# A change to a kernel

A Trainium2 kernel in raw Bass. Each change is traced through the code before it is run; then its result is given, and at the end why.

## The inputs

From the reference program:

~~~python
kernel_name = 'mk_early_fusion_d1_tok_img512_r4_22b54b'
~~~

The reference program's inputs, by name, type and shape:

~~~text
x: float32 [8, 3, 112, 112]
txt: float32 [8, 128, 128]
L0_tok_W_patch: float32 [768, 128]
L0_tok_b_patch: float32 [128]
L0_tok_pos_embed: float32 [1, 49, 128]
L0_tok_W_coord: float32 [128, 8]
L0_tok_b_coord: float32 [8]
L0_tok_W_spinor: float32 [128, 4]
L0_tok_b_spinor: float32 [4]
L0_tok_W_embed: float32 [8, 128]
L0_tok_b_embed: float32 [128]
L0_tok_ln_gamma: float32 [128]
L0_tok_ln_beta: float32 [128]
L0_tok_W_out: float32 [128, 128]
L0_tok_b_out: float32 [128]
L0_attn_W_qkv: float32 [128, 384]
L0_attn_b_qkv: float32 [384]
L0_attn_W_out: float32 [128, 128]
L0_attn_b_out: float32 [128]
L0_attn_decay_logits: float32 [8]
L0_attn_ln_g: float32 [128]
L0_attn_ln_b: float32 [128]
L0_ffn_attn_w: float32 [128, 1]
L0_ffn_attn_b: float32 [1]
L0_ffn_gate_w: float32 [128, 8]
L0_ffn_gate_b: float32 [8]
L0_ffn_w1: float32 [8, 128, 512]
L0_ffn_b1: float32 [8, 512]
L0_ffn_w2: float32 [8, 512, 128]
L0_ffn_b2: float32 [8, 128]
~~~

## The kernel

This version passes the check below. Parts that the changes do not touch are left out, as marked.

~~~python
from contextlib import ExitStack
import numpy as np
import concourse.bass as bass
from concourse import mybir
F32 = mybir.dt.float32
BF16 = mybir.dt.bfloat16
I32 = mybir.dt.int32
U32 = mybir.dt.uint32
ALU = mybir.AluOpType
ACT = mybir.ActivationFunctionType
AX_X = mybir.AxisListType.X
BATCH, CHANNELS, IMAGE, PATCH = 8, 3, 112, 16
GRID = IMAGE // PATCH
PATCHES = GRID * GRID
PATCH_DIM = CHANNELS * PATCH * PATCH
PATCH_CHUNKS = PATCH_DIM // 128
SPLIT = PATCH_CHUNKS // 2
TEXT = 128
D = 128
COORDS, SPINOR = 8, 4
SPINOR_AT = 32
SEQ = PATCHES + TEXT
COLS = BATCH * SEQ
TOK_COLS = BATCH * PATCHES
TOK_HALF = TOK_COLS // 2
# ... lines 26 to 30 left out
PER = 2
GROUPS = BATCH // PER
GC = PER * SEQ
# ... lines 34 to 40 left out
TEXT_A, TEXT_B, IMG_A, IMG_B = range(4)
SET_COLS = (BATCH // 2 * TEXT, BATCH // 2 * TEXT, TOK_HALF, TOK_HALF)
SET_AT = [sum(SET_COLS[:n]) for n in range(5)]
# ... lines 44 to 50 left out
AT = {}
# ... lines 52 to 57 left out
CODES = SPINOR_AT + SPINOR
W1_AT, W2_AT, B1_AT, B2_AT = 0, HIDDEN, 2 * HIDDEN, 2 * HIDDEN + HID_CHUNKS
EXPERT_COLS = B2_AT + 1
def build(nc, patches, text, w_patch, params, experts, out):
    ctx = ExitStack()
    with ctx:
        def sb(name, shape, dt=F32):
            return ctx.enter_context(nc.sbuf_tensor(name, shape, dt))
        def sem(name):
            return ctx.enter_context(nc.semaphore(name))
        prm = sb("prm", [128, LOADED_COLS])
        mean_tab = sb("mean_tab", [128, 128])
        spinor_tab = sb("spinor_tab", [CODES, 128])
        position = sb("position", [128, SEQ])
        patch_in = sb("patch_in", [128, 2, PATCH_CHUNKS, TOK_HALF])
        patch_w = sb("patch_w", [128, PATCH_CHUNKS, D])
        expert_w = sb("expert_w", [128, EXPERTS, EXPERT_COLS])
        x_tok = sb("x_tok", [128, 2, TOK_HALF])
        coord_spin = sb("coord_spin", [128, 2, TOK_HALF])
        manifold, x_enh, tok_sq, tok_log, tok_rstd, tok_n = [patch_in[:, :, n, :] for n in range(PATCH_CHUNKS)]
        h = sb("h", [128, COLS])
        h_beta = sb("h_beta", [128, COLS])
        xn = sb("xn", [128, COLS])
# ... lines 81 to 85 left out
        den_log = [sb(f"den_log{n}", [128, GC]) for n in range(2)]
        rden = sb("rden", [128, COLS])
        att = sb("att", [128, COLS])
        sq1 = sb("sq1", [128, SET_AT[-1]])
        rstd1 = sb("rstd1", [128, SET_AT[-1]])
        q_exp = sb("q_exp", [128, SET_AT[-1]])
# ... lines 92 to 95 left out
        bias_v2 = sb("bias_v2", [128, 2 * D])
        decay_q = sb("decay_q", [128, SEQ])
        decay_pair = sb("decay_pair", [128, 2, SEQ])
        decay_k = sb("decay_k", [128, SEQ])
        ones = sb("ones", [128, SEQ])
# ... lines 101 to 106 stand in the diff
        euler = sb("euler", [PER, EXPERTS])
        v_all = [sb(f"v_all{p}", [128, 2 * HEADS, 2 * HEAD]) for p in range(2)]
# ... lines 109 to 115 stand in the diff
        pool_prod = sb("pool_prod", [128, 2, SEQ])
        score_neg_max = sb("score_neg_max", [128, BATCH])
        score_bias = sb("score_bias", [128, BATCH])
        exp_sum = sb("exp_sum", [128, BATCH])
# ... lines 120 to 140 left out
        ps = ctx.enter_context(nc.psum_tensor("ps", [128, 8 * BANK], F32))
        def P(name):
            at, n = AT[name]
            return prm[:, at:at + n]
        def bank(k, n=GC, rows=slice(0, 128), at=0):
            return ps[rows, k * BANK + at:k * BANK + at + n]
        def gcols(t, g):
            return t[:, g * GC:(g + 1) * GC]
# ... lines 149 to 166 left out
        SPREAD_BANKS = (3, POST_Y, 3, 3)
        GATES_AT = (GATE_AT, GATE_AT, GATE_AT, SPREAD_AT)
        SPREADS_AT = (SPREAD_AT, SPREAD_AT, SPREAD_AT, SPREAD_AT + 2 * PER * TOP)
# ... lines 170 to 178 left out
        def set_view(t, s):
            half = s % 2
            by_batch = t[:, :].rearrange("p (b l) -> p b l", b=BATCH)[:, half * BATCH // 2:(half + 1) * BATCH // 2, :]
            return by_batch[:, :, 0:PATCHES] if s >= IMG_A else by_batch[:, :, PATCHES:SEQ]
        def shaped(flat):
            return flat.rearrange("p (b l) -> p b l", b=BATCH // 2)
# ... lines 185 to 188 left out
        def hid_place(u, c):
            return bank(HID_BANKS[hid_set(u)][c // 2], SEQ, at=(c % 2) * SEQ)
        def out_place(u):
            if u < 2:
                return bank(POST_Y, SEQ, at=u * SEQ)
            return bank(OUT_BANKS[u % 2], SEQ)
        def set_bank(s, which):
            if s == IMG_B:
                return tok_bank(1, which % 2)
            return bank(SET_BANKS[s][which], SET_COLS[s])
        def dense(t, s):
            return t[:, SET_AT[s]:SET_AT[s + 1]]
        def set_decay(t, s):
            part = t[:, 0:PATCHES] if s >= IMG_A else t[:, PATCHES:SEQ]
            return part.unsqueeze(1).to_broadcast([128, BATCH // 2, part.shape[1]])
        def tok_bank(a, which, rows=slice(0, 128)):
# ... lines 205 to 210 stand in the diff
        position_ready = sem("position_ready")
        early_params_loaded = sem("early_params_loaded")
        patches_loaded = [[sem(f"patches_loaded{n}_{c}") for c in range(2)] for n in range(2)]
        params_loaded = sem("params_loaded")
# ... lines 215 to 233 left out
        ln1_centered = [sem(f"ln1_centered{n}") for n in range(4)]
        ln1_squared = [sem(f"ln1_squared{n}") for n in range(4)]
# ... lines 236 to 239 left out
        q_parts_ready = [sem(f"q_parts_ready{n}") for n in range(4)]
        k_done = [sem(f"k_done{n}") for n in range(4)]
        k_parts_ready = [sem(f"k_parts_ready{n}") for n in range(4)]
        setup_vec = sem("setup_vec")
# ... lines 244 to 250 stand in the diff
        tok_log_ready = sem("tok_log_ready")
        tok_rstd_ready = sem("tok_rstd_ready")
        den_done = sem("den_done")
        den_log_ready = sem("den_log_ready")
# ... lines 255 to 273 left out
        eo_ready = sem("eo_ready")
        v_zeroed = sem("v_zeroed")
        w_out_step = sem("w_out_step")
        v_done = sem("v_done")
# ... lines 278 to 286 stand in the diff
        ln1_normed = [sem(f"ln1_normed{n}") for n in range(4)]
        h_beta_ready = sem("h_beta_ready")
        v_ready = sem("v_ready")
        mask_scores_done = sem("mask_scores_done")
# ... lines 291 to 314 left out
        def _(sp):
# ... lines 316 to 318 left out
            sp.dma_start(prm[:, 0:EARLY_COLS], params[:, 0:EARLY_COLS]).then_inc(early_params_loaded, 16)
            sp.dma_start(prm[:, EARLY_COLS:MID_COLS], params[:, EARLY_COLS:MID_COLS]).then_inc(mid_params_loaded, 16)
# ... lines 321 to 326 left out
            with sp.Fori(0, BATCH) as b:
                at = sp.snap(b * SEQ)
                added = sp.snap(b * TOP + TOP)
                sp.wait_ge(acc_ready, added)
                sp.dma_start(out[:, bass.ds(at, SEQ)], out_sb[:, bass.ds(at, SEQ)]).then_inc(out_stored, 16)
            sp.wait_ge(out_stored, 16 * BATCH)
        @block.gpsimd
        def _(pool):
# ... lines 335 to 337 left out
            nc.gpsimd.tensor_copy(mask_all[:, 0:2 * SEQ].rearrange("p (r l) -> p r l", r=2)[:, :, 0:LO],
                                  P("causal").unsqueeze(1).to_broadcast([128, 2, LO])).then_inc(masks_ready, 1)
            nc.gpsimd.tensor_scalar(mask_all[:, 2 * SEQ:PAIR_COLS].rearrange("p (r l) -> p r l", r=2),
                                    P("causal")[:, LO - HI:LO].unsqueeze(1).to_broadcast([128, 2, HI]),
                                    P("causal")[:, LO - HI - 1:LO - HI], None, ALU.subtract).then_inc(masks_ready, 1)
            nc.gpsimd.tensor_copy(bias_v2[:].rearrange("p (n c) -> p n c", n=2),
                                  P("bias_v").unsqueeze(1).to_broadcast([128, 2, D])).then_inc(bias_v_ready, 1)
            def decay_keys(s):
                pool.wait_ge(k_elu_ready[s], 1)
                nc.gpsimd.tensor_tensor(set_view(k_dec, s), set_view(k_seq, s), set_decay(decay_k, s),
                                        ALU.mult).then_inc(k_dec_ready[s], 1)
            def multiply_sums(g):
                pool.wait_ge(q_elu_ready[TEXT_A + g // 2], 1)
                pool.wait_ge(q_elu_ready[IMG_A + g // 2], 1)
                pool.wait_ge(k_sum_ready, PER * (g + 1))
                nc.gpsimd.tensor_tensor(gcols(qk_sum, g), gcols(q_seq, g), gcols(k_sum, g),
                                        ALU.mult).then_inc(qk_sum_ready, 1)
            def add_beta(a):
                half = slice(a * COLS // 2, (a + 1) * COLS // 2)
                pool.wait_ge(text_loaded[a], 16)
                pool.wait_ge(tok_in_h, a + 1)
                nc.gpsimd.tensor_scalar(h_beta[:, half], h[:, half], P("attn_beta"), None, ALU.add)\
                    .then_inc(h_beta_ready, 1)
            def mask_copies(b):
# ... lines 362 to 367 left out
                nc.gpsimd.tensor_tensor(pair[:, :, HIGH_AT:PAIR_COLS], pair[:, :, HIGH_AT:PAIR_COLS],
                                        mask_all[:, HIGH_AT:PAIR_COLS].unsqueeze(1)
                                        .to_broadcast([128, 2, 2 * HI]), ALU.mult).then_inc(late_masked, 1)
# ... lines 371 to 418 left out
        def _(act):
# ... lines 420 to 422 left out
            nc.scalar.dma_start(set_view(h, TEXT_A), text[:, 0:BATCH // 2, :]).then_inc(text_loaded[0], 16)
            nc.scalar.dma_start(set_view(h, TEXT_B), text[:, BATCH // 2:BATCH, :]).then_inc(text_loaded[1], 16)
            nc.scalar.preload_act_table_set("natural_log_exp_and_others")
            act.wait_ge(early_params_loaded, 16)
# ... lines 427 to 433 stand in the diff
                    .then_inc(ln1_log[s], 1)
            def rstd_of_set(s):
                act.wait_ge(ln1_log[s], 1)
                nc.scalar.activation(dense(rstd1, s), dense(sq1, s), ACT.Exp, scale=-0.5)\
                    .then_inc(ln1_rstd_ready[s], 1)
            def q_exponent(s):
                act.wait_ge(q_done[s], 1)
                if s == IMG_B:
                    act.wait_ge(k_done[s], 1)
                nc.scalar.activation(dense(q_exp, s), set_bank(s, 2), ACT.Exp, bias=P("b_q"))\
                    .then_inc(q_parts_ready[s], 1)
            def q_positive(s):
                nc.scalar.activation(set_view(q_seq, s), shaped(set_bank(s, 2)), ACT.Relu, bias=P("b_q"))\
# ... lines 447 to 450 left out
            def k_parts(s):
                act.wait_ge(k_done[s], 1)
                nc.scalar.activation(dense(k_exp, s), set_bank(s, 3), ACT.Exp, bias=P("b_k"))\
                    .then_inc(k_parts_ready[s], 1)
                nc.scalar.activation(set_view(k_seq, s), shaped(set_bank(s, 3)), ACT.Relu, bias=P("b_k"))\
# ... lines 456 to 465 left out
            def spinor_square(a):
                rows = slice(SPINOR_AT, SPINOR_AT + SPINOR)
                act.wait_ge(coords_done, a + 1)
# ... lines 469 to 481 stand in the diff
                    .then_inc(tok_log_ready, 1)
                act.wait_ge(tok_log_ready, a + 1)
                nc.scalar.activation(tok_rstd[:, a, :], tok_log[:, a, :], ACT.Exp, scale=-0.5)\
                    .then_inc(tok_rstd_ready, 1)
            def copy_late(b):
                act.wait_ge(copy_scores_done, b + 1)
                nc.scalar.activation(s_all[b % 2][:, 2:4, :], score_banks(1), ACT.Identity).then_inc(copied, 1)
            def den_reciprocal(g):
                act.wait_ge(den_done, g + 1)
                nc.scalar.activation(den_log[g % 2][:], bank(VALUE), ACT.Ln, bias=eps_col[:, 1:2],
# ... lines 492 to 496 left out
            def square_out(g):
                act.wait_ge(out_done, g + 1)
                nc.scalar.activation(sq2[:, g % 2, :], bank(post_x(g)), ACT.Square, bias=out_stat[:, 3:4])\
                    .then_inc(out_squared, 1)
            def rstd_out(g):
                act.wait_ge(out_var_done, g + 1)
                nc.scalar.activation(sq2[:, g % 2, :], bank(out_var_bank(g)), ACT.Ln, bias=eps_col[:, 0:1])\
# ... lines 504 to 507 left out
            def square_h1(g):
                act.wait_ge(h1_centered, g + 1)
                nc.scalar.activation(sq2[:, g % 2, :], bank(post_y(g)), ACT.Square).then_inc(h1_squared, 1)
            def rstd_h1(g):
                act.wait_ge(h1_var_done, g + 1)
                nc.scalar.activation(sq2[:, g % 2, :], bank(h1_var_bank(g)), ACT.Ln, bias=eps_col[:, 0:1])\
# ... lines 514 to 517 left out
            def exp_pool(g):
                act.wait_ge(score_bias_ready, g + 1)
                for b in (PER * g, PER * g + 1):
                    raw = bcols(pool_exp, b) if g == GROUPS - 1 else bank(post_x(g), SEQ, at=(b % PER) * SEQ)
                    nc.scalar.activation(bcols(pool_exp, b), raw, ACT.Exp, bias=score_bias[:, b:b + 1],
                                         accum_out=exp_sum[:, b:b + 1]).then_inc(pool_exp_ready, 1)
            def gelu_hidden(u):
                if u >= 3:
                    act.wait_ge(down_done, u - 2)
                for c in range(HID_CHUNKS):
                    if c % 2 == 0:
                        act.wait_ge(up_done, u * 2 + (c // 2 + 1))
                    nc.scalar.activation(hid[u % 3][:, c, :], hid_place(u, c), ACT.Gelu,
                                         bias=w_fix[u % 8][:, B1_AT + c:B1_AT + c + 1]).then_inc(hid_ready, 1)
            def gelu_out(u):
# ... lines 533 to 535 left out
                nc.scalar.activation(eo[u % 2], out_place(u), ACT.Gelu,
                                     bias=w_fix[u % 8][:, B2_AT:B2_AT + 1]).then_inc(eo_ready, 1)
            def exp_gate(g):
                act.wait_ge(gate_shift_ready, g + 1)
                nc.scalar.activation(gl[:, g, 2, :], gl[:, g, 0, :], ACT.Exp, bias=gl[:, g, 1, 0:1],
                                     accum_out=gl[:, g, 1, 1:2]).then_inc(gate_exp_ready, 1)
# ... lines 542 to 548 stand in the diff
            tok_rstds(0)
            rstd_of_set(TEXT_A)
            q_exponent(TEXT_A)
            square_of_set(IMG_A)
            spinor_square(1)
            q_positive(TEXT_A)
            log_of_set(IMG_A)
            rstd_of_set(IMG_A)
# ... lines 557 to 563 stand in the diff
            log_of_set(TEXT_B)
            tok_rstds(1)
            rstd_of_set(TEXT_B)
            copy_late(1)
            den_reciprocal(0)
            square_of_set(IMG_B)
            q_parts(TEXT_B)
            log_of_set(IMG_B)
            rstd_of_set(IMG_B)
# ... lines 573 to 575 left out
            q_parts(IMG_B)
            k_parts(IMG_B)
# ... lines 578 to 628 left out
        def _(dve):
# ... lines 630 to 632 left out
            dve.memset(coord_spin[:], 0.0).then_inc(setup_vec, 1)
            dve.memset(mean_tab[:], 1.0 / D).then_inc(tables_ready, 1)
            dve.memset(spinor_tab[:], 0.0).then_inc(tables_ready, 1)
            dve.wait_ge(tables_ready, 2)
            dve.memset(spinor_tab[SPINOR_AT:CODES, :], 1.0).then_inc(tables_ready, 1)
            dve.wait_ge(setup_vec, 3)
            dve.tensor_tensor_scan(position[:], ones[:], ones[:], -1.0, ALU.mult, ALU.add).then_inc(position_ready, 1)
# ... lines 640 to 643 left out
            dve.tensor_scalar(lam[:, 1:2], lam[:, 0:1], 1.0, None, ALU.add).then_inc(setup_vec, 1)
# ... lines 645 to 647 left out
            dve.tensor_scalar(lam[:, 3:4], lam[:, 2:3], 0.01, 0.99, ALU.mult, ALU.add).then_inc(setup_vec, 1)
            def projection_weights():
                dve.wait_ge(params_loaded, 16)
                dve.reduce_sum(out_stat[:, 0:1], P("attn_out"), axis=AX_X).then_inc(w_out_step, 1)
                dve.tensor_scalar(pool_w128[:], ones[:, 0:128], P("pool_w"), None, ALU.mult).then_inc(w_out_step, 1)
                dve.wait_ge(w_out_step, 2)
                dve.tensor_scalar(out_stat[:, 1:2], out_stat[:, 0:1], 1.0 / D, None, ALU.mult)\
                    .then_inc(w_out_step, 1)
                dve.wait_ge(w_out_step, 3)
                dve.tensor_scalar(w_out_c[:], P("attn_out"), out_stat[:, 1:2], None, ALU.subtract)\
                    .then_inc(w_out_step, 1)
            def projection_bias():
                dve.wait_ge(v_done, 1)
                dve.tensor_tensor(out_stat[:, 3:4], P("b_attn_out"), bank(VALUE, 1, at=2 * D), ALU.subtract)\
                    .then_inc(w_out_step, 1)
            def decay_tables():
                dve.wait_ge(decay_ready, 2)
                dve.wait_ge(pair_mask_ready, 1)
                for r in range(2):
                    dve.tensor_scalar(decay_pair[:, r, :], decay_q[:], pair_mask[:, r:r + 1], float(HEAD) ** -0.5,
                                      ALU.mult, ALU.mult).then_inc(pair_decay_ready, 1)
            def pair_masks():
                dve.wait_ge(early_params_loaded, 16)
                dve.tensor_reduce(pair_mask[:], P("head_mask").rearrange("p (j r) -> p r j", r=2), axis=AX_X,
                                  op=ALU.add).then_inc(pair_mask_ready, 1)
            def add_positions(a):
                dve.wait_ge(early_params_loaded, 16)
                dve.wait_ge(embed_done, a + 1)
                dve.scalar_tensor_tensor(out=shaped(x_tok[:, a, :]), in0=shaped(tok_bank(a, 0)), scalar=P("b_patch"),
                                         in1=P("pos").unsqueeze(1).to_broadcast([128, BATCH // 2, PATCHES]),
                                         op0=ALU.add, op1=ALU.add).then_inc(x_ready, 1)
            def coordinates(a):
                dve.wait_ge(coords_done, a + 1)
# ... lines 681 to 707 stand in the diff
                                         in1=set_view(q_seq, s), op0=ALU.min, op1=ALU.add).then_inc(q_elu_ready[s], 1)
            def pair_queries(s):
                at, n = (0, PATCHES) if s >= IMG_A else (PATCHES, TEXT)
                shape = [128, 2, BATCH // 2, n]
# ... lines 712 to 715 left out
                dve.tensor_tensor(pairs[:, :, half * BATCH // 2:(half + 1) * BATCH // 2, at:at + n],
                                  set_view(q_seq, s).unsqueeze(1).to_broadcast(shape),
                                  decay_pair[:, :, at:at + n].unsqueeze(2).to_broadcast(shape),
                                  ALU.mult).then_inc(q_pair_ready[s], 1)
            def elu_k(s):
                dve.wait_ge(k_parts_ready[s], 2)
                dve.scalar_tensor_tensor(out=set_view(k_seq, s), in0=shaped(dense(k_exp, s)), scalar=1.0,
                                         in1=set_view(k_seq, s), op0=ALU.min, op1=ALU.add).then_inc(k_elu_ready[s], 1)
            def decay_keys(s):
                dve.wait_ge(k_elu_ready[s], 1)
                dve.tensor_tensor(set_view(k_dec, s), set_view(k_seq, s), set_decay(decay_k, s),
                                  ALU.mult).then_inc(k_dec_ready[s], 1)
            def running_sums(b):
                dve.wait_ge(k_elu_ready[TEXT_A + b // 4], 1)
                dve.wait_ge(k_elu_ready[IMG_A + b // 4], 1)
                dve.tensor_tensor_scan(bcols(k_sum, b), lam[:, 3:4].to_broadcast([128, SEQ]), bcols(k_seq, b), 0.0,
                                       ALU.mult, ALU.add).then_inc(k_sum_ready, 1)
            def add_value_bias(b):
# ... lines 734 to 739 left out
                dve.tensor_tensor(halves, bank(VALUE, 2 * D).rearrange("p (j r c) -> p j r c", r=2, c=HEAD),
                                  bias_v2[:].rearrange("p (j r c) -> p j r c", r=2, c=HEAD),
                                  ALU.add).then_inc(v_ready, 1)
            def mask(b):
# ... lines 744 to 746 left out
                dve.tensor_tensor(s_all[b % 2][:, 0:2, :], score_banks(0),
                                  mask_all[:].unsqueeze(1).to_broadcast([128, 2, PAIR_COLS]),
                                  ALU.mult).then_inc(masked, 1)
            def divide(b):
                dve.wait_ge(rden_ready, b // PER + 1)
                dve.wait_ge(av_done, b + 1)
                dve.tensor_tensor(bcols(att, b), bank(AV, SEQ), bcols(rden, b), ALU.mult).then_inc(att_ready, 1)
            def residual(g):
# ... lines 755 to 757 left out
                dve.scalar_tensor_tensor(out=bank(post_x(g)), in0=bank(post_x(g)), scalar=out_stat[:, 3:4],
                                         in1=rstd2[:, g % 2, :], op0=ALU.add, op1=ALU.mult).then_inc(out_mul, 1)
                dve.wait_ge(h_beta_ready, g // 2 + 1)
                dve.wait_ge(out_mul, g + 1)
                dve.scalar_tensor_tensor(out=gcols(h1, g), in0=bank(post_x(g)), scalar=P("attn_gamma"),
                                         in1=gcols(h_beta, g), op0=ALU.mult, op1=ALU.add).then_inc(h1_ready, 1)
            def normalize_h1(g):
                dve.wait_ge(h1_rstd_ready, g + 1)
                dve.tensor_tensor(gcols(xn3, g), bank(post_y(g)), rstd2[:, g % 2, :], ALU.mult).then_inc(h1_normed, 1)
# ... lines 767 to 777 left out
            def score_shifts(g):
# ... lines 779 to 785 left out
                dve.tensor_reduce(score_neg_max[:, two], raw.rearrange("p (b l) -> p b l", b=PER),
                                  axis=AX_X, op=ALU.max, negate=True).then_inc(score_max_ready, 1)
                dve.wait_ge(score_max_ready, g + 1)
                dve.scalar_tensor_tensor(out=score_bias[:, two], in0=score_neg_max[:, two], scalar=P("pool_b"),
                                         in1=P("pool_b").to_broadcast([128, PER]), op0=ALU.subtract,
                                         op1=ALU.add).then_inc(score_bias_ready, 1)
# ... lines 792 to 802 left out
            def gate_logits(g):
                dve.wait_ge(gate_done, g + 1 if g < 2 else GROUPS)
                dve.tensor_tensor(gl[:, g, 0, :], bank(GATE_BANKS[g], EXPERTS, slice(0, PER), at=GATES_AT[g]),
                                  P("bias_gate")[0:PER, :], ALU.add).then_inc(gate_logits_ready, 1)
# ... lines 807 to 809 left out
            def gate_top(*groups):
# ... lines 811 to 815 left out
                for g in groups:
                    dve.wait_ge(gate_step[g], 1)
                    dve.tensor_tensor(gl[:, g, 3, :], gl[:, g, 2, :], gl[:, g, 1, 2:3].to_broadcast([PER, EXPERTS]),
                                      ALU.mult).then_inc(gate_step[g], 1)
# ... lines 820 to 832 left out
                for g in groups:
                    dve.wait_ge(gate_step[g], 7)
                    dve.tensor_tensor(gate_cat[:, g, 0, :], gl[:, g, 4, 0:TOP],
                                      gl[:, g, 1, 4:5].to_broadcast([PER, TOP]), ALU.mult)\
                        .then_inc(gate_step[g], 1)
                for g in groups:
                    dve.wait_ge(gate_step[g], 8)
                    for kind in range(2):
                        dve.tensor_tensor(gate_rows[:, g, kind, :].rearrange("p (b s) -> p b s", s=TOP),
                                          P("diag")[0:PER, 0:PER * TOP].rearrange("p (b s) -> p b s", s=TOP),
                                          gate_cat[:, g, kind, :].unsqueeze(1).to_broadcast([PER, PER, TOP]),
                                          ALU.mult).then_inc(gate_rows_ready, 1)
            def shift_gates(g):
                dve.wait_ge(gate_shift_ready, g + 1)
                dve.tensor_tensor(gl[:, g, 4, :], gl[:, g, 0, :], gl[:, g, 1, 0:1].to_broadcast([PER, EXPERTS]),
                                  ALU.add).then_inc(gates_shifted, 1)
            def sum_gates(g):
                dve.wait_ge(gate_exp_ready, g + 1)
                dve.reduce_sum(gl[:, g, 1, 1:2], gl[:, g, 2, :], axis=AX_X).then_inc(gates_summed, 1)
            def keep_gates(g):
                n = PER * TOP
                dve.wait_ge(gate_bcast_done, g + 1 if g < 2 else GROUPS)
                src, at = SPREAD_BANKS[g], SPREADS_AT[g]
                dve.tensor_copy(gate_all[:, g * n:(g + 1) * n], bank(src, n, at=at)).then_inc(gates_ready, 1)
                dve.tensor_copy(expert_of[:, g * n:(g + 1) * n], bank(src, n, slice(0, 1), at=at + n))\
                    .then_inc(gates_ready, 1)
            last = GROUPS - 1
            def combine(b):
                u = 2 * b
                dve.wait_ge(eo_ready, u + 1)
                dve.scalar_tensor_tensor(out=acc, in0=eo[0], scalar=gate_all[:, u:u + 1], in1=bcols(h1, b),
                                         op0=ALU.mult, op1=ALU.add).then_inc(acc_ready, 1)
            def combine_last(b):
# ... lines 866 to 868 left out
                dve.scalar_tensor_tensor(out=bcols(out_sb, b), in0=eo[1], scalar=gate_all[:, u:u + 1], in1=acc,
                                         op0=ALU.mult, op1=ALU.add).then_inc(acc_ready, 1)
                dve.wait_ge(acc_ready, u + 1)
# ... lines 872 to 877 stand in the diff
            tok_normalize(0)
            normalize_set(TEXT_A)
            add_positions(1)
            tokens_out(0)
            coordinates(1)
            elu_q(TEXT_A)
            normalize_set(IMG_A)
            pair_queries(TEXT_A)
            elu_k(TEXT_A)
            elu_q(IMG_A)
            elu_k(IMG_A)
            pair_queries(IMG_A)
            decay_keys(TEXT_A)
            decay_keys(IMG_A)
# ... lines 892 to 909 left out
            normalize_set(IMG_B)
# ... lines 911 to 914 left out
            elu_k(IMG_B)
            elu_q(IMG_B)
            decay_keys(IMG_B)
            pair_queries(IMG_B)
# ... lines 919 to 984 left out
        def _(pe):
            def mm(*args, **kw):
                return nc.tensor.matmul(*args, **kw)
            qkv = P("qkv")
            center = P("center")
            mean = mean_tab[:]
            def keep_warm(products, at):
                for _ in range(products):
                    mm(bank(at, SEQ), ones[:, 0:128], ones[:], start=True, stop=True)
            def embed(a, first, end):
                for c in range(first, end):
# ... lines 996 to 998 left out
                    last = mm(tok_bank(a, 0), patch_w[:, c, :], patch_in[:, a, c, :], start=(c == 0),
# ... lines 1000 to 1002 left out
            def coordinates(a):
                if a == 0:
                    pe.wait_ge(early_params_loaded, 16)
                pe.wait_ge(x_ready, a + 1)
                mm(tok_bank(a, 1, slice(0, CODES)), P("coord_spinor"), x_tok[:, a, :], start=True, stop=True)\
                    .then_inc(coords_done, 1)
            def manifolds(a):
                if a == 0:
# ... lines 1011 to 1042 stand in the diff
                    pe.wait_ge(mid_params_loaded, 16)
                pe.wait_ge(ln1_normed[s], 1)
                mm(set_bank(s, 2), qkv[:, 0:D], set_view(xn, s), start=True, stop=True).then_inc(q_done[s], 1)
            def project_k(s):
                pe.wait_ge(ln1_normed[s], 1)
                if s == TEXT_B:
                    pe.wait_ge(q_parts_ready[TEXT_B], 2)
                mm(set_bank(s, 3), qkv[:, D:2 * D], set_view(xn, s), start=True, stop=True).then_inc(k_done[s], 1)
            pe.wait_ge(setup_vec, 1)
            keep_warm(WARM_UPS, POST_Y)
            def denominators(g):
                pe.wait_ge(qk_sum_ready, g + 1)
                pe.wait_ge(v_ready, (2, 3, 5, 7)[g])
                mm(bank(VALUE), P("block_ones"), gcols(qk_sum, g), start=True, stop=True).then_inc(den_done, 1)
            def values(b):
# ... lines 1058 to 1066 left out
                at = b * SEQ
                mm(bank(VALUE, D), xn[:, at:at + LO], qkv[:, 2 * D:3 * D], start=True, stop=True)
                if b == 0:
                    mm(bank(VALUE, 1, at=2 * D), mean, P("b_attn_out"), start=True, stop=True)
                mm(bank(VALUE, D, at=D), xn[:, at + HI:at + SEQ], qkv[:, 2 * D:3 * D], start=True, stop=True)\
                    .then_inc(v_done, 1)
            def scores(b):
                at = b * SEQ
                if b % 4 == 0:
                    pe.wait_ge(q_pair_ready[TEXT_A + b // 4], 1)
                    pe.wait_ge(q_pair_ready[IMG_A + b // 4], 1)
                    pe.wait_ge(k_dec_ready[TEXT_A + b // 4], 1)
                    pe.wait_ge(k_dec_ready[IMG_A + b // 4], 1)
# ... lines 1080 to 1084 left out
                for j in range(PAIRS):
                    mm(bank(j, 2 * SEQ), k_dec[row_group(j), at:at + LO], q_pair[row_group(j), :, at:at + SEQ],
# ... lines 1087 to 1110 left out
            def project_out(g):
                pe.wait_ge(att_ready, PER * (g + 1))
                if g == 0:
                    pe.wait_ge(k_parts_ready[IMG_B], 2)
                elif g < GROUPS - 1:
                    pe.wait_ge(h1_normed, g)
                mm(bank(post_x(g)), w_out_c[:], gcols(att, g), start=True, stop=True).then_inc(out_done, 1)
            def variance_out(g):
# ... lines 1119 to 1123 left out
                mm(bank(out_var_bank(g)), mean, sq2[:, g % 2, :], start=True, stop=True).then_inc(out_var_done, 1)
            def center_h1(g):
# ... lines 1126 to 1128 left out
                mm(bank(post_y(g)), center, gcols(h1, g), start=True, stop=True).then_inc(h1_centered, 1)
            def variance_h1(g):
# ... lines 1131 to 1133 left out
                mm(bank(h1_var_bank(g)), mean, sq2[:, g % 2, :], start=True, stop=True).then_inc(h1_var_done, 1)
# ... lines 1135 to 1139 left out
            def pool_scores(g):
                pe.wait_ge(h1_normed, g + 1)
                mm(bank(post_x(g)), pool_w128[:], gcols(xn3, g), start=True, stop=True).then_inc(score_done, 1)
            def gates(g):
# ... lines 1144 to 1150 left out
                if g == 0:
                    mm(bank(VALUE, 1, at=SPREAD_AT), center, P("pool_w"), start=True, stop=True)\
                        .then_inc(pool_wc_done, 1)
                mm(bank(GATE_BANKS[g], EXPERTS, slice(0, PER), at=GATES_AT[g]), pooled[:, PER * g:PER * g + PER], P("gate"),
                   start=True, stop=True).then_inc(gate_done, 1)
            def spread_gates(g):
# ... lines 1157 to 1163 left out
                mm(bank(SPREAD_BANKS[g], 2 * PER * TOP, at=SPREADS_AT[g]), ones[0:PER, 0:128],
# ... lines 1165 to 1167 left out
            def up(u):
# ... lines 1169 to 1178 left out
                for c in range(HID_CHUNKS):
                    product = mm(hid_place(u, c), w_fix[u % 8][:, W1_AT + 128 * c:W1_AT + 128 * (c + 1)],
                                 bcols(xn3, u // TOP), start=True, stop=True)
                    if c % 2:
                        product.then_inc(up_done, 1)
            def down(u):
# ... lines 1185 to 1191 left out
                for c in range(HID_CHUNKS):
                    product = mm(out_place(u), w_fix[u % 8][:, W2_AT + 128 * c:W2_AT + 128 * (c + 1)],
                                 hid[u % 3][:, c, :], start=(c == 0), stop=(c == HID_CHUNKS - 1))
                product.then_inc(down_done, 1)
# ... lines 1196 to 1212 stand in the diff
            project_q(IMG_A)
            project_k(IMG_A)
            manifolds(1)
# ... lines 1216 to 1226 left out
            center_set(IMG_B)
            values(2)
            variance_set(IMG_B)
# ... lines 1230 to 1233 left out
            project_q(IMG_B)
            project_k(IMG_B)
# ... lines 1236 to 1300 left out
def _param_array(t):
    prm = np.zeros((128, PARAM_COLS), np.float32)
    def put(name, a, row=0):
        at, n = AT[name]
# ... lines 1305 to 1307 left out
    at, _ = AT["coord_spinor"]
# ... lines 1309 to 1345 left out
def kernel(**inputs):
# ... lines 1347 to 1363 left out
    args = [nc.dram_tensor(k, a.shape, mybir.dt.from_np(a.dtype), kind="ExternalInput").ap()
# ... lines 1365 to 1369 left out
~~~

## The check

Each version is built for the chip and then run in the instruction-level simulator with its race detector on. The run must end, and the outputs must be finite and agree with the reference within bounds. A version can fail by a data race, a semaphore race, a deadlock, NaN or inf, wrong values, a read of memory that it has not written, or a refusal by the build. The simulator fills memory that was never written with NaN and refuses most reads of bytes that still belong to an earlier tile. The race detector takes semaphore waits and drains, with what follows from them, as order. Queue order serves between TensorE's matmuls and transposes, except in the row-tile case below; on another engine it does not order a compute instruction's write after an earlier compute instruction's read, whatever the distance. It also counts as data races, when nothing orders them, two engines on one PSUM bank and 32-partition quadrant, reads included; two matmuls from different row tiles of one tiling mode into one bank and quadrant; and two Pool instructions in which different Q7 cores both read or both write the same 16 partitions, the cores being counted from each operand's start partition. A wait on an engine's compute instruction covers its earlier compute instructions. Most reads of SBUF or PSUM bytes last written under another tensor's name are refused, padding included.

## Change 1, to the kernel above

~~~diff
--- before.py
+++ after.py
@@ -101,6 +101,9 @@
         lam = sb("lam", [128, 8])
         w_out_c = sb("w_out_c", [128, D])
         out_stat = sb("out_stat", [128, 4])
+        tok_w = sb("tok_w", [128, D])
+        tok_wc = sb("tok_wc", [128, D])
+        tok_stat = sb("tok_stat", [128, 4])
         pool_w128 = sb("pool_w128", [128, 128])
         pool_wc128 = sb("pool_wc128", [128, 128])
         eps_col = sb("eps_col", [128, 2])
@@ -109,7 +112,6 @@
         s_all = [sb(f"s_all{p}", [128, HEADS // 2, PAIR_COLS]) for p in range(2)]
         sq2 = sq1[:, 0:2 * GC].rearrange("p (n c) -> p n c", n=2)
         rstd2 = rstd1[:, 0:2 * GC].rearrange("p (n c) -> p n c", n=2)
-        attn_x = q_exp[:, 0:2 * GC].rearrange("p (n c) -> p n c", n=2)
         h1 = q_seq
         xn3 = k_sum
         pool_exp = qk_sum
@@ -205,6 +207,11 @@
             if a == 0:
                 return bank(which, TOK_HALF, rows)
             return bank(POST_X, TOK_HALF, rows, at=which * TOK_HALF)
+        TOK_CENTER, TOK_BIAS = 2, 3
+        def center_bank(a):
+            return bank(TOK_CENTER, TOK_HALF) if a == 0 else tok_bank(1, 0)
+        def out_bank(a):
+            return bank(TOK_BIAS, TOK_HALF) if a == 0 else tok_bank(1, 1)
         patch_w_loaded = [sem(f"patch_w_loaded{n}") for n in range(2)]
         mid_params_loaded = sem("mid_params_loaded")
         tables_ready = sem("tables_ready")
@@ -244,7 +251,9 @@
         coords_done = sem("coords_done")
         spinor_ready = sem("spinor_ready")
         manifold_done = sem("manifold_done")
-        manifold_ready = sem("manifold_ready")
+        spinor_sum_ready = sem("spinor_sum_ready")
+        tok_weight_step = sem("tok_weight_step")
+        tok_bias_done = sem("tok_bias_done")
         tok_centered = sem("tok_centered")
         tok_squared = sem("tok_squared")
         tok_var_done = sem("tok_var_done")
@@ -278,9 +287,7 @@
         embed_done = sem("embed_done")
         x_ready = sem("x_ready")
         coords_ready = sem("coords_ready")
-        enh_mul = sem("enh_mul")
         enh_ready = sem("enh_ready")
-        tok_mul = sem("tok_mul")
         tok_normed = sem("tok_normed")
         tok_out_done = sem("tok_out_done")
         tok_in_h = sem("tok_in_h")
@@ -427,7 +434,12 @@
             nc.scalar.activation(lam[:, 0:1], P("decay"), ACT.Exp, scale=-1.0).then_inc(setup_act, 1)
             def square_of_set(s):
                 act.wait_ge(ln1_centered[s], 1)
-                nc.scalar.activation(dense(sq1, s), set_bank(s, 0), ACT.Square).then_inc(ln1_squared[s], 1)
+                if s >= IMG_A:
+                    act.wait_ge(tok_weight_step, 6)
+                    nc.scalar.activation(dense(sq1, s), set_bank(s, 0), ACT.Square, bias=tok_stat[:, 3:4])\
+                        .then_inc(ln1_squared[s], 1)
+                else:
+                    nc.scalar.activation(dense(sq1, s), set_bank(s, 0), ACT.Square).then_inc(ln1_squared[s], 1)
             def log_of_set(s):
                 act.wait_ge(ln1_var_done[s], 1)
                 nc.scalar.activation(dense(sq1, s), set_bank(s, 1), ACT.Ln, bias=eps_col[:, 0:1])\
@@ -469,13 +481,12 @@
                 act.wait_ge(setup_vec, 4)
                 nc.scalar.activation(coord_spin[rows, a, :], tok_bank(a, 1, rows), ACT.Square,
                                      bias=P("b_coord_spinor")[rows, :]).then_inc(spinor_ready, 1)
-            def manifold_bias(a):
-                act.wait_ge(manifold_done, a + 1)
-                nc.scalar.activation(manifold[:, a, :], tok_bank(a, 0), ACT.Identity, bias=P("b_embed"))\
-                    .then_inc(manifold_ready, 1)
+            def spinor_sum(a):
+                act.wait_ge(manifold_done, (1, 3)[a])
+                nc.scalar.activation(manifold[:, a, :], tok_bank(a, 1), ACT.Identity).then_inc(spinor_sum_ready, 1)
             def tok_square(a):
                 act.wait_ge(tok_centered, a + 1)
-                nc.scalar.activation(tok_sq[:, a, :], tok_bank(a, 0), ACT.Square).then_inc(tok_squared, 1)
+                nc.scalar.activation(tok_sq[:, a, :], center_bank(a), ACT.Square).then_inc(tok_squared, 1)
             def tok_rstds(a):
                 act.wait_ge(tok_var_done, a + 1)
                 nc.scalar.activation(tok_log[:, a, :], tok_bank(a, 1), ACT.Ln, bias=eps_col[:, 0:1])\
@@ -542,7 +553,7 @@
             last = GROUPS - 1
             spinor_square(0)
             decays()
-            manifold_bias(0)
+            spinor_sum(0)
             square_of_set(TEXT_A)
             tok_square(0)
             log_of_set(TEXT_A)
@@ -557,7 +568,7 @@
             k_parts(TEXT_A)
             q_parts(IMG_A)
             k_parts(IMG_A)
-            manifold_bias(1)
+            spinor_sum(1)
             square_of_set(TEXT_B)
             tok_square(1)
             copy_late(0)
@@ -681,27 +692,55 @@
                 dve.tensor_scalar(coord_spin[0:COORDS, a, :], tok_bank(a, 1, slice(0, COORDS)),
                                   P("b_coord_spinor")[0:COORDS, :], None, ALU.add).then_inc(coords_ready, 1)
             def enhance(a):
-                dve.wait_ge(manifold_ready, a + 1)
-                dve.tensor_tensor(manifold[:, a, :], manifold[:, a, :], tok_bank(a, 1), ALU.mult)\
-                    .then_inc(enh_mul, 1)
-                dve.wait_ge(enh_mul, a + 1)
-                dve.tensor_tensor(x_enh[:, a, :], manifold[:, a, :], x_tok[:, a, :], ALU.add)\
-                    .then_inc(enh_ready, 1)
+                dve.wait_ge(spinor_sum_ready, a + 1)
+                dve.wait_ge(manifold_done, a + 2)
+                if a == 0:
+                    dve.scalar_tensor_tensor(out=x_enh[:, a, :], in0=tok_bank(a, 0), scalar=P("b_embed"),
+                                             in1=manifold[:, a, :], op0=ALU.add, op1=ALU.mult).then_inc(enh_ready, 1)
+                else:
+                    dve.scalar_tensor_tensor(out=manifold[:, a, :], in0=tok_bank(a, 0), scalar=P("b_embed"),
+                                             in1=manifold[:, a, :], op0=ALU.add, op1=ALU.mult).then_inc(enh_ready, 1)
+                    dve.wait_ge(enh_ready, 2)
+                    dve.tensor_tensor(x_enh[:, a, :], manifold[:, a, :], x_tok[:, a, :], ALU.add)\
+                        .then_inc(enh_ready, 1)
+            def token_weights():
+                dve.wait_ge(mid_params_loaded, 16)
+                dve.tensor_scalar(tok_w[:], P("tok_out"), P("tok_gamma"), None, ALU.mult).then_inc(tok_weight_step, 1)
+                dve.wait_ge(tok_weight_step, 1)
+                dve.reduce_sum(tok_stat[:, 0:1], tok_w[:], axis=AX_X).then_inc(tok_weight_step, 1)
+                dve.wait_ge(tok_weight_step, 2)
+                dve.tensor_scalar(tok_stat[:, 1:2], tok_stat[:, 0:1], 1.0 / D, None, ALU.mult)\
+                    .then_inc(tok_weight_step, 1)
+                dve.wait_ge(tok_weight_step, 3)
+                dve.tensor_scalar(tok_wc[:], tok_w[:], tok_stat[:, 1:2], None, ALU.subtract)\
+                    .then_inc(tok_weight_step, 1)
+            def token_bias():
+                dve.wait_ge(tok_bias_done, 1)
+                dve.tensor_tensor(tok_stat[:, 2:3], P("b_tok_out"), bank(TOK_BIAS, 1), ALU.add)\
+                    .then_inc(tok_weight_step, 1)
+            def token_bias_centered():
+                dve.wait_ge(tok_bias_done, 2)
+                dve.tensor_copy(tok_stat[:, 3:4], bank(TOK_BIAS, 1, at=4)).then_inc(tok_weight_step, 1)
             def tok_normalize(a):
                 dve.wait_ge(tok_rstd_ready, a + 1)
-                dve.scalar_tensor_tensor(out=tok_n[:, a, :], in0=tok_bank(a, 0), scalar=P("tok_gamma"),
-                                         in1=tok_rstd[:, a, :], op0=ALU.mult, op1=ALU.mult).then_inc(tok_mul, 1)
-                dve.wait_ge(tok_mul, a + 1)
-                dve.tensor_scalar(tok_n[:, a, :], tok_n[:, a, :], P("tok_beta"), None, ALU.add)\
-                    .then_inc(tok_normed, 1)
+                dve.tensor_tensor(tok_n[:, a, :], center_bank(a), tok_rstd[:, a, :], ALU.mult).then_inc(tok_normed, 1)
             def tokens_out(a):
-                dve.wait_ge(tok_out_done, a + 1)
-                dve.tensor_scalar(set_view(h, IMG_A + a), shaped(tok_bank(a, 0)), P("b_tok_out"), None,
+                if a == 0:
+                    dve.wait_ge(tok_out_done, 1)
+                else:
+                    dve.wait_ge(ln1_centered[IMG_B], 1)
+                dve.wait_ge(tok_weight_step, 5)
+                dve.tensor_scalar(set_view(h, IMG_A + a), shaped(out_bank(a)), tok_stat[:, 2:3], None,
                                   ALU.add).then_inc(tok_in_h, 1)
             def normalize_set(s):
                 dve.wait_ge(ln1_rstd_ready[s], 1)
-                dve.tensor_tensor(set_view(xn, s), shaped(set_bank(s, 0)), shaped(dense(rstd1, s)),
-                                  ALU.mult).then_inc(ln1_normed[s], 1)
+                if s >= IMG_A:
+                    dve.scalar_tensor_tensor(out=set_view(xn, s), in0=shaped(set_bank(s, 0)), scalar=tok_stat[:, 3:4],
+                                             in1=shaped(dense(rstd1, s)), op0=ALU.add, op1=ALU.mult)\
+                        .then_inc(ln1_normed[s], 1)
+                else:
+                    dve.tensor_tensor(set_view(xn, s), shaped(set_bank(s, 0)), shaped(dense(rstd1, s)),
+                                      ALU.mult).then_inc(ln1_normed[s], 1)
             def elu_q(s):
                 dve.wait_ge(q_parts_ready[s], 2)
                 dve.scalar_tensor_tensor(out=set_view(q_seq, s), in0=shaped(dense(q_exp, s)), scalar=1.0,
@@ -872,6 +911,9 @@
             add_positions(0)
             pair_masks()
             coordinates(0)
+            token_weights()
+            token_bias()
+            token_bias_centered()
             enhance(0)
             projection_weights()
             decay_tables()
@@ -1011,32 +1053,48 @@
                     pe.wait_ge(tables_ready, 3)
                 pe.wait_ge(coords_ready, a + 1)
                 pe.wait_ge(spinor_ready, a + 1)
-                mm(tok_bank(a, 0), P("embed")[0:CODES, :], coord_spin[0:CODES, a, :], start=True, stop=True)
-                mm(tok_bank(a, 1), spinor_tab[:], coord_spin[0:CODES, a, :], start=True, stop=True)\
+                product = mm(tok_bank(a, 1), spinor_tab[:], coord_spin[0:CODES, a, :], start=True, stop=True)
+                if a == 0:
+                    product.then_inc(manifold_done, 1)
+                mm(tok_bank(a, 0), P("embed")[0:CODES, :], coord_spin[0:CODES, a, :], start=True, stop=True)\
                     .then_inc(manifold_done, 1)
             def tok_center(a):
-                pe.wait_ge(enh_ready, a + 1)
-                mm(tok_bank(a, 0), center, x_enh[:, a, :], start=True, stop=True).then_inc(tok_centered, 1)
+                pe.wait_ge(enh_ready, (1, 3)[a])
+                mm(center_bank(a), center, x_enh[:, a, :], start=(a == 1), stop=True).then_inc(tok_centered, 1)
+            def tok_center_sum():
+                pe.wait_ge(early_params_loaded, 16)
+                pe.wait_ge(x_ready, 1)
+                mm(center_bank(0), center, x_tok[:, 0, :], start=True, stop=False)
+            def token_bias():
+                pe.wait_ge(mid_params_loaded, 16)
+                mm(bank(TOK_BIAS, 1), P("tok_out"), P("tok_beta"), start=True, stop=True).then_inc(tok_bias_done, 1)
+            def token_bias_centered():
+                pe.wait_ge(tok_weight_step, 5)
+                mm(bank(TOK_BIAS, 1, at=4), center, tok_stat[:, 2:3], start=True, stop=True).then_inc(tok_bias_done, 1)
             def tok_variance(a):
                 pe.wait_ge(tok_squared, a + 1)
                 mm(tok_bank(a, 1), mean, tok_sq[:, a, :], start=True, stop=True).then_inc(tok_var_done, 1)
             def tok_project(a):
-                if a == 0:
-                    pe.wait_ge(mid_params_loaded, 16)
+                pe.wait_ge(tok_weight_step, 4)
                 pe.wait_ge(tok_normed, a + 1)
-                mm(tok_bank(a, 0), P("tok_out"), tok_n[:, a, :], start=True, stop=True).then_inc(tok_out_done, 1)
+                mm(out_bank(a), tok_w[:], tok_n[:, a, :], start=True, stop=True).then_inc(tok_out_done, 1)
             def center_set(s):
                 if s >= IMG_A:
-                    pe.wait_ge(tok_in_h, s - IMG_A + 1)
+                    pe.wait_ge(tok_weight_step, 4)
+                    pe.wait_ge(tok_normed, s - IMG_A + 1)
+                    mm(set_bank(s, 0), tok_wc[:], tok_n[:, s - IMG_A, :], start=True, stop=True)\
+                        .then_inc(ln1_centered[s], 1)
                 else:
                     if s == TEXT_A:
                         pe.wait_ge(early_params_loaded, 16)
                     pe.wait_ge(text_loaded[s], 16)
-                mm(set_bank(s, 0), center, set_view(h, s), start=True, stop=True).then_inc(ln1_centered[s], 1)
+                    mm(set_bank(s, 0), center, set_view(h, s), start=True, stop=True).then_inc(ln1_centered[s], 1)
             def variance_set(s):
                 if s == TEXT_A:
                     pe.wait_ge(tables_ready, 1)
                 pe.wait_ge(ln1_squared[s], 1)
+                if s == IMG_B:
+                    pe.wait_ge(tok_in_h, 2)
                 mm(set_bank(s, 1), mean, dense(sq1, s), start=True, stop=True).then_inc(ln1_var_done[s], 1)
             def project_q(s):
                 if s == TEXT_A:
@@ -1196,17 +1254,20 @@
             embed(0, 0, SPLIT)
             embed(0, SPLIT, PATCH_CHUNKS)
             coordinates(0)
+            token_bias()
+            tok_center_sum()
             manifolds(0)
+            token_bias_centered()
             center_set(TEXT_A)
             tok_center(0)
             variance_set(TEXT_A)
             tok_variance(0)
             embed(1, 0, SPLIT)
             embed(1, SPLIT, PATCH_CHUNKS)
+            center_set(IMG_A)
             tok_project(0)
             project_q(TEXT_A)
             coordinates(1)
-            center_set(IMG_A)
             center_set(TEXT_B)
             variance_set(IMG_A)
             project_k(TEXT_A)
~~~

### Trace

1. The hunks in order. Hunk 1 adds tok_w, tok_wc and tok_stat. Hunk 2 drops the attn_x view. Hunk 3 adds center_bank (bank 2 or tok_bank(1,0)) and out_bank (bank 3 or tok_bank(1,1)). Hunks 4 and 5 swap semaphores: spinor_sum_ready, tok_weight_step and tok_bias_done come; manifold_ready, enh_mul and tok_mul go. Hunk 6 gives square_of_set a bias for image sets. Hunk 7 replaces manifold_bias by spinor_sum and makes tok_square read center_bank. Hunks 8 and 9 change the two calls. Hunk 10 rewrites enhance, tok_normalize, tokens_out and normalize_set, and adds the weight and bias steps on VectorE. Hunk 11 calls them. Hunk 12 rewrites manifolds, tok_center, tok_project, center_set and variance_set. Hunk 13 reorders TensorE.

2. Space: 2·128 + 4 floats per partition are added, about 1 KiB. The total cannot be formed from the printed lines, and the growth is small.

3. The tok_weight_step counts on VectorE. token_weights makes 1, 2, 3, 4, each after a wait on the previous value. token_bias makes 5 after `dve.wait_ge(tok_bias_done, 1)`. token_bias_centered makes 6 after tok_bias_done 2. TensorE's second increment waits `tok_weight_step, 5`. Each increment is single-engine and ordered, so no value can be reached another way. TensorE order is token_bias, tok_center_sum, manifolds(0), token_bias_centered; manifolds(0) needs coordinates(0), which VectorE issues before token_weights. No cycle arises there.

4. Bank 3: is the VectorE read of column 0 ordered against TensorE's write of column 4? The write waits step 5, which is the end of that read. The read of column 4 gives step 6. tok_project(0) then writes bank 3 after tok_normed 1, later on VectorE. Ordered.

5. manifold_done: a=0 adds 1 after the bank 1 product and 1 after the bank 0 product, giving 2; a=1 adds only at its second product, giving 3. spinor_sum waits (1, 3) and enhance waits a+2, that is 2 and 3. For a=0, ScalarE reads bank 1 and VectorE bank 0. For a=1 both views lie in POST_X, but enhance(1) also waits `spinor_sum_ready, a + 1` = 2, so the ScalarE read has ended. This pairing is closed.

6. enh_ready: a=0 adds one; a=1 adds two with a wait of 2 between; tok_center waits (1, 3). The counts match. In a=0 x_tok is not added by VectorE; `mm(center_bank(0), center, x_tok[:, 0, :], start=True, stop=False)` and the later `start=(a == 1)` product add up in bank 2. By the Trainium skill's PSUM page, another first_mm in that bank between them would clear the bits. Between them stand manifolds(0) in banks 1 and 0, the bias in bank 3, and center_set(TEXT_A) in SET_BANKS[TEXT_A][0]. SET_BANKS is left out, so this stays open without a finding.

7. Arithmetic. tok_w scales row k by gamma; the beta product plus b_tok_out gives the folded bias. tok_wc subtracts each row's mean over the free dimension, which is the centring of the output features. tok_stat column 3 is the centred bias, added in square_of_set and in normalize_set. The results agree with the old chain. Scalars and one-PSUM-input operands are legal: enhance takes PSUM in0 and SBUF in1, and token_bias has one PSUM input.

8. normalize_set for image sets has no printed wait for step 6. ln1_rstd_ready comes from ScalarE after square_of_set, which waited step 6, so the order follows.

9. The second image half. With TOK_HALF = 196, tok_bank(1, 0) is POST_X columns 0 to 195 and tok_bank(1, 1) is columns 196 to 391: one bank, all four quadrants. set_bank(IMG_B, which) returns the same two views.
 TensorE: tok_project(1) writes tok_bank(1,1) after tok_normed 2. center_set(IMG_B) waits tok_normed 2 and writes tok_bank(1,0). It used to wait `tok_in_h, s - IMG_A + 1` = 2, and that wait is gone.
 VectorE: tokens_out(1) now waits `ln1_centered[IMG_B], 1` and reads tok_bank(1,1). Hence it cannot meet center_set(IMG_B) on the bank.
 TensorE's variance_set(IMG_B) waits `tok_in_h, 2` before overwriting tok_bank(1,1), which closes that write.

10. What does ScalarE do on the same event? square_of_set(IMG_B) waits `ln1_centered[s], 1` and `tok_weight_step, 6`, then reads set_bank(IMG_B, 0) = tok_bank(1,0) in POST_X. tokens_out(1) waits the same ln1_centered[IMG_B] and step 5, then reads the other half of POST_X. Neither waits for the other: tok_in_h is not waited on by square_of_set, and ln1_squared[IMG_B] is not waited on by tokens_out. The PSUM page states that a ScalarE read with a VectorE read on one bank and quadrant collides even at disjoint columns, and the check counts it.

11. Could an earlier ScalarE wait order it? Printed before square_of_set(IMG_B) are tok_rstds(1), rstd_of_set(TEXT_B), copy_late(1) and den_reciprocal(0). For ScalarE to come after tokens_out(1), one of these must depend on something VectorE does after it. den_reciprocal(0) waits den_done 1 from denominators(0), which waits v_ready 2. values(2) follows center_set(IMG_B) directly and reuses bank VALUE; `(2, 3, 5, 7)[g]` asks only two value biases before denominators(0), so that product belongs before values(2), hence before center_set(IMG_B). It precedes ln1_centered[IMG_B] and cannot cover tokens_out(1), which starts only after that. copy_late(1) must also be fed before variance_set(IMG_B), since that waits ln1_squared[IMG_B], and only values(2) lies between. No path remains that way.

12. Could the reverse order hold, VectorE after the square? Its place among lines 892 to 909 is left out, but it precedes anything that needs ln1_squared[IMG_B]: variance_set(IMG_B) waits tok_in_h 2, so nothing after variance_set(IMG_B) can be waited on before tokens_out(1). A wait on ScalarE's later work there would be circular, because log_of_set(IMG_B) needs variance_set(IMG_B). q_parts(TEXT_B) follows the square on ScalarE; a VectorE elu_q(TEXT_B) placed before tokens_out(1) would order it, but those call lines are not printed. Apart from that possibility the two reads are concurrent.

13. The remaining moves. center_set(IMG_A) goes ahead of tok_project(0) and project_q(TEXT_A), into a SET_BANKS bank not printed. tokens_out(0) reads bank 3 after tok_out_done 1. h for IMG_B is still written before add_beta through tok_in_h 2. A cycle through tokens_out(1)'s new wait would need TensorE to require, before center_set(IMG_B), VectorE work behind it; the calls are left out, so none is shown.

14. Weighing: the forecast is a data race on bank POST_X between ScalarE's Square for IMG_B and VectorE's tokens_out(1). A deadlock through the unprinted VectorE order, or a cleared sum in bank 2, ranks behind it as merely possible.

Verdict before the run: it fails with a data race (chance of passing: 17 in 100).

### Result

The version failed with a data race.

~~~text
PsumBankConflict: PSUM bank conflict (core 0): DVE READ(ps) and the earlier Activation READ(ps) both use PSUM bank 6, partitions 0-31, and nothing orders them: the earlier instruction is Activation instruction #41 and engine DVE is only synchronized with Activation instructions through #37.
Prior Instruction I-507 : ACT Activation wait:S[tok_weight_step]>=6 out=[dt.float32@sq1_set+1220:[[1416, 128], [1, 196]]] in=[dt.float32@ps_set+3072:[[4096, 128], [1, 196]], dt.float32@tok_stat_set+3:[[4, 128], [1, 1]], 1, 0] func=ActivationFunctionType.Square  update:S[ln1_squared3]++1
Current Instruction I-886 : DVE TensorScalarPtr wait:S[tok_weight_step]>=5 out=[dt.float32@h_set+708:[[1416, 128], [177, 4], [1, 49]]] in=[dt.float32@ps_set+3268:[[4096, 128], [1, 196]], dt.float32@tok_stat_set+2:[[4, 128], [1, 1]]] op0=AluOpType.add reverse0=False op1=AluOpType.bypass reverse1=False apply_transpose=False is_tensor_scalar_addr=False is_scalar_tensor_tensor=False is_tensor_tensor_scan=False negate_second_output=False  update:S[tok_in_h]++1
~~~

## Trying a fix

Step 10 found this fault. Activation #41 is the Square for IMG_B at `ps_set+3072`, and the DVE read at `ps_set+3268` is `tokens_out(1)`. Both follow `ln1_centered[IMG_B]`. DVE is ordered only through #37, so it must wait for `ln1_squared[IMG_B]`.

~~~diff
--- before.py
+++ after.py
@@ -729,5 +729,5 @@
                     dve.wait_ge(tok_out_done, 1)
                 else:
-                    dve.wait_ge(ln1_centered[IMG_B], 1)
+                    dve.wait_ge(ln1_squared[IMG_B], 1)
                 dve.wait_ge(tok_weight_step, 5)
                 dve.tensor_scalar(set_view(h, IMG_A + a), shaped(out_bank(a)), tok_stat[:, 2:3], None,
~~~

The square waits for the centred product and signals `ln1_squared[IMG_B]`, so the new wait keeps the old order and adds the missing one. `variance_set(IMG_B)` still waits for `tok_in_h` 2. A cycle would need the square to depend on VectorE work behind `tokens_out(1)`, but the message shows #41 as the earlier instruction, which makes that unlikely. A second fault hidden in the unprinted later calls is the main risk. Chance of passing: 84 in 100.

The patched version passed the check.

The pass confirms that `ln1_squared[IMG_B]` orders the two reads and closes no cycle; it was not run on a chip. The patch cures the fault. It rules out any overlap of the Square with `tokens_out(1)`; `variance_set(IMG_B)` already waited for both before the patch. "it must wait for `ln1_squared[IMG_B]`" is too strong: a wait for `tok_in_h` 2 in `square_of_set`, for IMG_B alone, would give the opposite order.

## Why change 1 failed

Before the change, `center_set` waited `tok_in_h` 2 before it signalled `ln1_centered[IMG_B]`, so the Square followed `tokens_out(1)`. The change moved that wait to `variance_set`, behind the Square.

The deciding rule is in the check and the Trainium skill's PSUM page: a ScalarE read and a VectorE read of one bank and quadrant collide even at disjoint columns. If they overlap on a chip, the page reports error 1004 and mostly wrong read data.

The trace in hindsight. Step 10 decided it. One slip: step 3 says 1 to 4 come "each after a wait on the previous value"; the first waits `mid_params_loaded, 16`, and only 2, 3 and 4 wait on the previous value.

Step 11 placed `denominators(0)` by inference, since its call is not printed, and step 12 left open an `elu_q(TEXT_B)` ahead of `tokens_out(1)`. The message settles both for this pair: the Square was the earlier read, and VectorE had not synchronized with it.

Step 6 left `SET_BANKS` open and step 13 a cycle. The patched version keeps `center_set(TEXT_A)` between the two products of the bank 2 sum, and `tokens_out(1)` waits for a still later event than in the change. It passed, so neither a cleared sum nor a cycle showed.

To carry over. When a wait moves from the producer of an event to a later consumer, list every engine that starts on that event and check whether two of them read or write the same PSUM bank and quadrant with nothing that orders them, disjoint columns included.
